# A change to a kernel

A Trainium2 kernel in raw Bass. Each change is traced through the code before it is run; then its result is given, and at the end why.

## The inputs

The reference program's inputs, by name, type and shape:

~~~text
L0_attn_x: float32 [8, 512, 256]
L0_attn_wq: float32 [64, 256]
L0_attn_wk: float32 [64, 256]
L0_attn_wv: float32 [64, 256]
L0_attn_wo: float32 [256, 64]
L0_ffn_gate_w: float32 [8, 256]
L0_ffn_wg: float32 [8, 256, 352]
L0_ffn_wu: float32 [8, 256, 352]
L0_ffn_wd: float32 [8, 352, 256]
L0_ffn_swg: float32 [256, 704]
L0_ffn_swu: float32 [256, 704]
L0_ffn_swd: float32 [704, 256]
L1_attn_Wq: float32 [256, 256]
L1_attn_bq: float32 [256]
L1_attn_Wk: float32 [256, 256]
L1_attn_bk: float32 [256]
L1_attn_Wv: float32 [256, 256]
L1_attn_bv: float32 [256]
L1_attn_Wp: float32 [256, 256]
L1_attn_bp: float32 [256]
L1_ffn_W1: float32 [8, 256, 1024]
L1_ffn_W2: float32 [8, 1024, 256]
L1_ffn_Wg: float32 [256, 8]
L1_ffn_bg: float32 [8]
~~~

## The kernel

This version passes the check below. Parts that the changes do not touch are left out, as marked.

~~~python
from contextlib import ExitStack
import concourse.bass as bass
from concourse import mybir
F32 = mybir.dt.float32
F32R = mybir.dt.float32r
BF16 = mybir.dt.bfloat16
I32 = mybir.dt.int32
ALU = mybir.AluOpType
ACT = mybir.ActivationFunctionType
AX = mybir.AxisListType
P = 128
B, N, E = 8, 512, 256
TPB = N // P
NT = B * TPB
EC = E // P
D0 = 64
NX = 8
TOP0, TOP1 = 2, 1
INTER = 352
SI = 704
HID = 1024
NBLK0 = NT * TOP0 + NX - 1
NBLK1 = NT * TOP1 + NX - 1
H, DH = 16, 16
G = 4
SLOT = 64
EPS = 1e-5
MASKED = -3.0e38
class Lane:
    def __init__(self, sem):
        self.sem, self.count, self.todo, self.seen = sem, 0, [], {}
    def wait(self, *marks):
        for sem, value in marks:
            if self.seen.get(sem.name, 0) < value:
                self.seen[sem.name] = value
                self.todo.append(lambda e, sem=sem, value=value: e.wait_ge(sem, value))
    def do(self, emit):
        self.todo.append(emit)
    def mark(self, emit):
        self.count += 1
        self.todo.append(lambda e: emit(e).then_inc(self.sem, 1))
        return (self.sem, self.count)
    def dma(self, channel, emit):
        channel[1] += 16
        self.todo.append(lambda e: emit(e).then_inc(channel[0], 16))
        return (channel[0], channel[1])
class Ring:
    def __init__(self, slots, readers=None):
        self.slots, self.readers, self.at = slots, {} if readers is None else readers, 0
        self.taken = set()
    def take(self, lane):
        slot = self.slots[self.at % len(self.slots)]
        self.at += 1
        assert slot not in self.taken, slot
        self.taken.add(slot)
        for part in slot if isinstance(slot, tuple) else (slot,):
            lane.wait(*self.readers.get(part, ()))
        return slot
    def give(self, slot, *marks):
        self.taken.remove(slot)
        for part in slot if isinstance(slot, tuple) else (slot,):
            self.readers[part] = marks
def pipeline(n, steps):
    for t in range(n + len(steps) - 1):
        for k in reversed(range(len(steps))):
            if 0 <= t - k < n:
                steps[k](t - k)
def build(nc, a, out):
    ctx = ExitStack()
    with ctx:
        def sb(name, shape, dt=F32):
            return ctx.enter_context(nc.sbuf_tensor(name, shape, dt))
        def sem(name):
            return ctx.enter_context(nc.semaphore(name))
        def channel(name):
            return [sem(name), 0]
        X = sb("X", [P, NT, E])
        ARENA = 32768
        arena_at = nc.sbuf_base
        arena = sb("arena", [P, ARENA])
        def over(name, word, shape, dt):
            return nc.alloc_sbuf_tensor_at(name, shape, dt, offset=arena_at + 4 * word)
        q_rows = over("q_rows", 0, [P, 2, TPB, H * SLOT], F32R)
        k_rows = over("k_rows", 8192, [P, TPB, H * SLOT], F32R)
        qT = over("qT", 12288, [P, H // 2, N], F32R)
        kT = over("kT", 16384, [P, H // 2, N], F32R)
        work = sb("work", [P, 8192])
        ident = sb("ident", [P, P])
        before = sb("before", [P, P])
# ... lines 90 to 115 left out
        normed = [nc.dram_tensor(f"normed{l}", [NT * P, E], F32, kind="Internal").ap() for l in range(2)]
        resid = nc.dram_tensor("resid", [NT * P, E], F32, kind="Internal").ap()
        results = nc.dram_tensor("results", [NBLK0 * P, E], F32, kind="Internal").ap()
        psum = ctx.enter_context(nc.psum_tensor("psum", [P, 8, 512], F32))
        bank_readers = {}
        def banks(slots):
            return Ring(slots, bank_readers)
        block = ctx.enter_context(nc.Block())
        pe, act, dve, pool, sp = (Lane(sem(f"s_{n}")) for n in ("pe", "act", "dve", "pool", "sp"))
# ... lines 125 to 135 left out
        def carve(t, at, *shape):
            n = 1
            for s in shape:
                n *= s
            v = t[:, at:at + n]
            names = "abcd"[:len(shape)]
            if len(shape) > 1:
                v = v.rearrange(f"p ({' '.join(names)}) -> p {' '.join(names)}",
                                **{k: s for k, s in zip(names, shape)})
            return v
        wu0 = carve(arena, 0, NX, EC, 2 * INTER)
        DC = 3
        IC = [P, P, INTER - 2 * P]
        wd0 = carve(arena, 11264, NX, DC, E)
        sgu = carve(arena, 17408, EC, 2, SI)
        SC = [P] * 5 + [SI - 5 * P]
        sdn = carve(arena, 20224, len(SC), E)
        xnT_all = carve(arena, 21760, B, EC, N)
        w_qkv = carve(arena, 30720, EC, 3 * E)
# ... lines 155 to 163 left out
        pool.do(lambda e: e.memset(minus_half[:, :], -0.5))
        made = pool.mark(lambda e: e.memset(ident[:, :], 0.0))
        pool.wait(made)
        k_ident = pool.mark(lambda e: e.affine_select(
            out=ident[:, :], in_=ident[:, :], compare_op=ALU.not_equal, fill=1.0, base=0,
            pattern=[[-1, P]], channel_multiplier=1))
        pool.do(lambda e: e.memset(ones[:, :], 1.0))
        pool.do(lambda e: e.memset(mask[:, :], 0.0))
        made = pool.mark(lambda e: e.memset(before[:, :], 1.0))
        pool.wait(made)
        pool.do(lambda e: e.affine_select(out=before[:, :], in_=before[:, :], compare_op=ALU.is_gt, fill=0.0,
                                          base=0, pattern=[[1, P]], channel_multiplier=-1))
# ... lines 176 to 181 left out
        dve.do(lambda e: e.tensor_copy(count[:, :], iota_i[:, :]))
        made = pool.mark(lambda e: e.iota(token_of[:, 0, 0:1], [[1, 1]], base=0, channel_multiplier=1))
        dve.wait(made)
        dve.do(lambda e: e.tensor_copy(row_no[:, :], token_of[:, 0, 0:1]))
        made = dve.mark(lambda e: e.memset(restart[:, :, :], 1.0))
        dve.wait(made)
        dve.do(lambda e: e.memset(restart[:, :, 0:1], 0.0))
        dve.do(lambda e: e.tensor_scalar(blk_first[:, :], blk_no[:, 0:NT], float(P), None, ALU.mult))
# ... lines 190 to 193 left out
        for b in range(B):
            k_x.append(sp.dma(c_x[b], lambda e, b=b: e.dma_start(X[:, b * TPB:(b + 1) * TPB, :], x_in[:, b, :, :])))
        act.dma(c_wa, lambda e: e.dma_start(w_kv, a["wkvT"].rearrange("(c p) n -> p c n", p=P)))
        act.dma(c_wa, lambda e: e.dma_start(w_q, a["wqT"].rearrange("(c p) n -> p c n", p=P)))
# ... lines 198 to 217 left out
        def norm_stats(b):
            for t in range(b * TPB, (b + 1) * TPB):
                tile_stats(t)
            norm_scale(b)
        def tile_stats(t):
            dve.wait(k_resid[t])
            k_stats[t] = dve.mark(lambda e: e.bn_stats(stats[:, t % (2 * TPB), :], X[:, t, :]))
        def norm_scale(b):
            ts = range(b * TPB, (b + 1) * TPB)
            dve.wait(k_stats[ts[-1]])
            for t in ts:
                m = dve.mark(lambda e, t=t: e.bn_aggr(mv[:, t, :], stats[:, t % (2 * TPB), :]))
            dve.wait(m)
            s = slice(b * TPB, (b + 1) * TPB)
            m = dve.mark(lambda e: e.tensor_scalar(veps[:, s], mv[:, s, 1], EPS, None, ALU.add))
            pool.wait(m)
            k_rstd[b] = pool.mark(lambda e: e.tensor_tensor(rstd[:, s], veps[:, s], minus_half[:, s], ALU.pow))
        def norm_apply(t, dst):
            dve.wait(k_rstd[t // TPB])
            return dve.mark(lambda e: e.tensor_scalar(dst, X[:, t, :], mv[:, t, 0:1], rstd[:, t:t + 1],
                                                      ALU.subtract, ALU.mult))
        xn_ring = Ring([0, 1])
        a_banks = tr_banks = banks([6, 7])
        xnT_ring = Ring([0, 1])
        def norm_batch(b, ring):
            s = ring.take(dve)
            for t in range(TPB):
                m = norm_apply(b * TPB + t, xn[:, s, t, :])
            return s, m
        def keep_normed(l, b, s, k):
            sp.wait(k)
            return sp.dma(c_norm_out[s], lambda e: e.dma_start(
                normed[l].rearrange("(b t p) c -> p b t c", p=P, t=TPB)[:, b, :, :], xn[:, s, :, :]))
        def transpose_batch(s, k_xn, dst, ring_of_banks, ring, *others):
            pe.wait(k_ident, k_xn)
            marks = []
            for c in range(EC):
                bk = ring_of_banks.take(pe)
                for t in range(TPB):
                    emit = lambda e, bk=bk, t=t, c=c: e.transpose(
                        psum[:, bk, t * P:(t + 1) * P], xn[:, s, t, c * P:(c + 1) * P], ident[:, :])
                    m = pe.mark(emit) if t == TPB - 1 else pe.do(emit)
                lane = (act, dve)[c]
                lane.wait(m)
                if c == 0:
                    k = act.mark(lambda e, bk=bk, c=c: e.activation(dst[:, c, :], psum[:, bk, :], ACT.Copy))
                else:
                    k = dve.mark(lambda e, bk=bk, c=c: e.tensor_copy(dst[:, c, :], psum[:, bk, :]))
                ring_of_banks.give(bk, k)
                marks.append(k)
            ring.give(s, m, *others)
            return marks
# ... lines 270 to 274 left out
        scale = (3.0 / D0) ** 0.5
        kv_readers, en_readers, ew_readers = (Ring([0, 1]) for _ in range(3))
        qT_readers = Ring([0, 1, 2, 3])
        def a_norm(b):
            st[b]["xn"] = norm_batch(b, xn_ring)
        def a_turn(b):
            s, k = st[b]["xn"]
            xs = xnT_ring.take(act)
            dve.wait(*xnT_ring.readers.get(xs, ()))
            st[b]["xnT"] = xs, transpose_batch(s, k, xnT[:, xs, :, :], tr_banks, xn_ring)
        def a_qkv(b):
# ... lines 286 to 288 left out
            for t in range(TPB):
                for c in range(EC):
                    emit = lambda e, t=t, c=c: e.matmul(
                        psum[:, bk, t * P:(t + 1) * P], xnT[:, xs, c, t * P:(t + 1) * P], w_kv[:, c, :],
                        start=(c == 0), stop=(c == EC - 1))
                    m = pe.mark(emit) if (t, c) == (TPB - 1, EC - 1) else pe.do(emit)
            s = kv_readers.take(act)
            act.wait(m)
# ... lines 297 to 300 left out
            for c in range(EC):
                emit = lambda e, c=c: e.matmul(psum[0:D0, bq, :], w_q[:, c, :], xnT[:, xs, c, :],
                                               start=(c == 0), stop=(c == EC - 1))
                m = pe.mark(emit) if c else pe.do(emit)
            xnT_ring.give(xs, m)
            qs = qT_readers.take(dve)
# ... lines 307 to 310 left out
        def a_energy(b):
# ... lines 312 to 314 left out
            for t in range(TPB):
                emit = lambda e, t=t: e.matmul(psum[0:D0, bk, 0:D0], kv_sb[:, s, t, D0:2 * D0], kv_sb[:, s, t, 0:D0],
                                               start=(t == 0), stop=(t == TPB - 1))
                m = pe.mark(emit) if t == TPB - 1 else pe.do(emit)
            kv_readers.give(s, m)
            q = en_readers.take(act)
# ... lines 321 to 324 left out
        def a_fold(b):
            s, k = st[b]["en"]
            pe.wait(k)
            bk = a_banks.take(pe)
            m = pe.mark(lambda e: e.matmul(psum[0:D0, bk, 0:E], en_sb[0:D0, s, :], w_o, start=True, stop=True))
            en_readers.give(s, m)
            q = ew_readers.take(act)
            act.wait(m)
            k = act.mark(lambda e: e.activation(ew_sb[0:D0, q, :], psum[0:D0, bk, 0:E], ACT.Copy, scale=scale))
            a_banks.give(bk, k)
            st[b]["ew"] = q, k
        def a_out(b):
# ... lines 337 to 339 left out
            for h in range(TPB // 2):
                bk = a_banks.take(pe)
                for u in range(2):
                    t = 2 * h + u
                    emit = lambda e, t=t, u=u, bk=bk: e.matmul(
                        psum[:, bk, u * E:(u + 1) * E], qT_sb[0:D0, qs, t * P:(t + 1) * P], ew_sb[0:D0, s, :],
                        start=True, stop=True)
                    m = pe.mark(emit) if u else pe.do(emit)
                t0 = b * TPB + 2 * h
                dve.wait(m)
# ... lines 350 to 356 left out
        def gate(l, b, src, ks, ring):
            pe.wait(k_wa, *ks)
            bk = ring.take(pe)
            for t in range(TPB):
                for c in range(EC):
                    emit = lambda e, t=t, c=c: e.matmul(
                        psum[:, bk, t * NX:(t + 1) * NX], src[:, c, t * P:(t + 1) * P], w_gate[:, l, c, :],
                        start=(c == 0), stop=(c == EC - 1))
                    m = pe.mark(emit) if (t, c) == (TPB - 1, EC - 1) else pe.do(emit)
            dve.wait(m)
            k = dve.mark(lambda e: e.tensor_copy(
# ... lines 368 to 370 left out
        def m_norm(b):
            s, k = norm_batch(b, xn_ring)
            st[b]["xn2"] = s, k, keep_normed(0, b, s, k)
        def m_turn(b):
            s, k, kept = st[b]["xn2"]
            st[b]["kept"] = kept
            st[b]["xnT_all"] = transpose_batch(s, k, xnT_all[:, b, :, :], tr_banks, xn_ring, kept)
        def m_gate(b):
            st[b]["gate"] = gate(0, b, xnT_all[:, b, :, :], st[b]["xnT_all"], a_banks)[1]
        found = {}
        def route(l, k_logits, ring, at):
            top, nblk = (TOP0, TOP1)[l], (NBLK0, NBLK1)[l]
            names = ["lg", "sc", "eq", "cand", "hot0", "hot1", "tot", "incl", "slot"]
            v = {n: carve(work, at + 256 * i, NT, NX) for i, n in enumerate(names[:8])}
# ... lines 385 to 387 left out
            def step(emit):
                m = dve.mark(emit)
                dve.wait(m)
                return m
            dve.wait(k_logits, k_const, k_bias)
            if l == 0:
# ... lines 394 to 405 left out
                yield
            else:
                step(lambda e: e.tensor_tensor(v["sc"], logits[:, :, :], each(b_gate[:, :]), ALU.add))
                yield
# ... lines 410 to 424 left out
            if top == 2:
# ... lines 426 to 437 left out
                chosen = v["eq"]
            else:
                chosen = v["hot0"]
            pe.wait(k)
# ... lines 442 to 460 left out
                cmp, blk_first[:, :].rearrange("p (o t) -> p o t", o=1).broadcast_to([P, NX, NT]),
                incl[:, :, NT - 1:NT].broadcast_to([P, NX, NT]), ALU.is_lt))
            yield
            step(lambda e: e.tensor_reduce(n_x, cmp, AX.X, ALU.add))
            yield
            step(lambda e: e.tensor_scalar(n_x, n_x, 1.0, None, ALU.max))
            yield
            upto = small[:, 9, 0:NX]
            step(lambda e: e.tensor_tensor_scan(upto, ones[:, 0:NX], n_x, 0.0, ALU.mult, ALU.add))
            yield
            first = small[:, 10, 0:NX]
            step(lambda e: e.tensor_tensor(first, upto, n_x, ALU.subtract))
            yield
            step(lambda e: e.tensor_scalar(first, first, float(P), None, ALU.mult))
            yield
            step(lambda e: e.tensor_tensor(tot, tot, first.rearrange("p (x o) -> p x o", o=1).broadcast_to([P, NX, NT]),
                                           ALU.add))
            yield
            slot = carve(work, at + 256 * 7, NT, NX)
            k = step(lambda e: e.tensor_tensor(slot, rank, tot.rearrange("p x t -> p t x"), ALU.add))
            yield
            ring.give(k_bank, k)
            for j in range(top):
                step(lambda e, j=j: e.tensor_tensor(v["cand"], slot, v[f"hot{j}"], ALU.mult))
                yield
                step(lambda e: e.tensor_reduce(sm(11), v["cand"], AX.X, ALU.add))
                yield
                k_slot = step(lambda e, j=j: e.tensor_copy(slot_of[:, (0, TOP0)[l] + j, :], sm(11)))
                yield
            ends = carve(work, at, nblk, NX)
            step(lambda e: e.tensor_tensor(
                ends, blk_no[:, 0:nblk].rearrange("p (b o) -> p b o", o=1).broadcast_to([P, nblk, NX]),
                upto.rearrange("p (o x) -> p o x", o=1).broadcast_to([P, nblk, NX]), ALU.is_ge))
            yield
            which = carve(work, at + 256 * 3, nblk)
            step(lambda e: e.tensor_reduce(which, ends, AX.X, ALU.add))
            yield
            k_expert = step(lambda e: e.tensor_scalar(blk_expert[:, l, 0:nblk], which, float(NX - 1), None, ALU.min))
            yield
            found["slot", l], found["expert", l] = k_slot, k_expert
        def invert(l, ring, at, kept):
            top, nblk = (TOP0, TOP1)[l], (NBLK0, NBLK1)[l]
            CH = 4
            hot_r = [carve(work, at + i * CH * P // 2, CH * P // 2).bitcast(BF16)
                     .rearrange("p (t r) -> p t r", t=CH) for i in range(2)]
            at_b = at + CH * P
            nb = CH * 3 * nblk // 2
            hot_b = [carve(work, at_b + i * nb, nb).bitcast(BF16)
                     .rearrange("p (t k b) -> p t k b", t=CH, k=3) for i in range(2)]
            part = small[:, 0:4, :]
            bk = ring.take(pe)
            piece = Ring([0, 1])
            k_slot = found["slot", l]
            dve.wait(*kept)
            last = (top - 1, NT // CH - 1)
            for j in range(top):
                col = (0, TOP0)[l] + j
                dve.wait(k_slot)
                ints = [part[:, i, :].bitcast(I32) for i in range(2)]
                dve.do(lambda e, col=col: e.tensor_scalar(ints[0], slot_of[:, col, :], P - 1, None, ALU.bitwise_and))
                k = dve.mark(lambda e, col=col: e.tensor_scalar(ints[1], slot_of[:, col, :], P.bit_length() - 1, None,
                                                                ALU.arith_shift_right))
                dve.wait(k)
                k = dve.mark(lambda e: e.tensor_copy(part[:, 2:4, :], part[:, 0:2, :].bitcast(I32)))
                dve.wait(k)
                for q in range(NT // CH):
                    s = piece.take(dve)
                    ts = slice(q * CH, (q + 1) * CH)
                    spread = lambda v, n: v.rearrange("p (t o) -> p t o", o=1).broadcast_to([P, CH, n])
                    repeat = lambda v: v.rearrange("p (o n) -> p o n", o=1).broadcast_to([P, CH, v.shape[1]])
                    dve.do(lambda e, s=s, ts=ts: e.tensor_tensor(
                        hot_r[s], repeat(count[:, :]), spread(part[:, 2, ts], P), ALU.is_equal))
                    k = dve.mark(lambda e, s=s, ts=ts: e.tensor_tensor(
                        hot_b[s][:, :, 2, :], repeat(blk_no[:, 0:nblk]), spread(part[:, 3, ts], nblk), ALU.is_equal))
                    dve.wait(k)
                    kb = dve.mark(lambda e, s=s, ts=ts: e.tensor_tensor(
                        hot_b[s][:, :, 0, :], hot_b[s][:, :, 2, :], spread(count[:, ts], nblk), ALU.mult))
                    kc = dve.mark(lambda e, s=s: e.tensor_scalar(
                        hot_b[s][:, :, 1, :], hot_b[s][:, :, 2, :], row_no[:, 0:1], None, ALU.mult))
                    pe.wait(kc)
                    for t in range(CH):
                        first, final = (j, q, t) == (0, 0, 0), (j, q, t) == (*last, CH - 1)
                        emit = lambda e, s=s, t=t, first=first, final=final: e.matmul(
                            psum[:, bk, 0:3 * nblk], hot_r[s][:, t, :], hot_b[s][:, t, :, :].rearrange("p k b -> p (k b)"),
                            start=first, stop=final)
                        m = pe.mark(emit) if t == CH - 1 else pe.do(emit)
                    piece.give(s, m)
                    yield
            tile_no, row, taken = (psum[:, bk, i * nblk:(i + 1) * nblk] for i in range(3))
            f = [carve(work, at + i * P, nblk) for i in range(3)]
            dve.wait(m)
            k = dve.mark(lambda e: e.tensor_copy(f[0], row))
            dve.wait(k)
            k = dve.mark(lambda e: e.scalar_tensor_tensor(f[1], tile_no, float(P), f[0], ALU.mult, ALU.add))
            dve.wait(k)
            k_token = dve.mark(lambda e: e.tensor_copy(token_of[:, l, 0:nblk], f[1]))
            if l == 1:
                k = dve.mark(lambda e: e.scalar_tensor_tensor(f[2], taken, -float(2 * NT * P), f[1], ALU.mult, ALU.add))
                dve.wait(k)
                k = dve.mark(lambda e: e.tensor_scalar(f[2], f[2], float(2 * NT * P), None, ALU.add))
                dve.wait(k)
                k_token = dve.mark(lambda e: e.tensor_copy(token_out[:, :], f[2]))
            ring.give(bk, k_token)
            found["token", l] = k_token
        h_banks = banks([(2, 3), (4, 5)])
        y_banks = banks([(0, 1)])
        sil = carve(work, 5120, 2, N)
        aT_s = carve(work, 6656, 3, N)
        sil_ring, aT_ring = Ring([0, 1]), Ring([0, 1, 2])
        NC = len(SC)
        sh = {}
        def s_up(b, c):
            pe.wait(k_sh, *st[b]["xnT_all"])
            w = SC[c]
            pair = h_banks.take(pe)
            for u in range(2):
                for k in range(EC):
                    emit = lambda e, u=u, k=k: e.matmul(
                        psum[0:w, pair[u], :], sgu[:, k, u, c * P:c * P + w], xnT_all[:, b, k, :],
                        start=(k == 0), stop=(k == EC - 1))
                    m = pe.mark(emit) if k else pe.do(emit)
                if u == 0:
                    mg = m
            s = sil_ring.take(act)
            act.wait(mg)
            ka = act.mark(lambda e: e.activation(sil[0:w, s, :], psum[0:w, pair[0], :], ACT.Silu))
            q = aT_ring.take(dve)
            dve.wait(ka, m)
            kd = dve.mark(lambda e: e.tensor_tensor(aT_s[0:w, q, :], sil[0:w, s, :], psum[0:w, pair[1], :], ALU.mult))
            h_banks.give(pair, kd)
            sil_ring.give(s, kd)
            sh[b, c] = q, kd
        def s_down(b, c):
# ... lines 594 to 599 left out
            for t in range(TPB):
                emit = lambda e, t=t: e.matmul(
                    psum[:, ys[t // 2], (t % 2) * E:(t % 2 + 1) * E], aT_s[0:w, q, t * P:(t + 1) * P], sdn[0:w, c, :],
                    start=(c == 0 and t % 2 == 0), stop=(c == NC - 1 and t % 2 == 1), skip_group_check=True)
                m = pe.mark(emit) if t == TPB - 1 else pe.do(emit)
            aT_ring.give(q, m)
            if c == NC - 1:
# ... lines 607 to 614 left out
        def run(todo):
            for step in sorted(todo):
                for _, f, args in sorted(todo[step], key=lambda x: x[0]):
                    f(*args)
        def at(todo, step, rank, f, *args):
            todo.setdefault(step, []).append((rank, f, args))
        def load_attention_weights():
            sp.wait(*[m for marks in qT_readers.readers.values() for m in marks])
            sp.dma(c_wc, lambda e: e.dma_start(w_qkv, a["wqkvT"].rearrange("(c p) n -> p c n", p=P)))
            found["wc"] = sp.dma(c_wc, lambda e: e.dma_start(w_p, a["wpT"].rearrange("(c p) n -> p c n", p=P)))
        def find_rows(l, k_gate, ring, at_route, at_invert, kept):
            yield from route(l, k_gate, ring, at_route)
            yield from invert(l, ring, at_invert, kept)
        finder = []
        def find_some(n):
            if not finder:
                finder.append(find_rows(0, st[B - 1]["gate"], a_banks, 2048, 0, [st[b]["kept"] for b in (B - 2, B - 1)]))
            for _ in range(n):
                next(finder[0], None)
        ab = {}
        A_STEPS = [norm_stats, a_norm, a_turn, a_qkv, a_energy, a_fold, a_out, norm_stats, m_norm, m_turn, m_gate]
        PACE, LEAD = 3, 11
        for b in range(B):
            for k, f in enumerate(A_STEPS):
                at(ab, PACE * b + k, len(A_STEPS) - k, f, b)
            for c in range(NC):
                at(ab, LEAD + NC * b + c, 10, s_up, b, c)
                at(ab, LEAD + NC * b + c + 2, 0, s_down, b, c)
        routed_at = PACE * (B - 1) + len(A_STEPS)
        at(ab, routed_at, 20, load_attention_weights)
        for step in range(routed_at, LEAD + NC * B):
# ... lines 646 to 650 left out
        def load_rows(l, b, ring, xs, k_all):
            s = ring.take(pool)
            pool.wait(*k_all)
            return s, pool.dma(c_rows[s], lambda e: e.indirect_dma_start(
                out=xs[:, s, :], out_offset=None, in_=normed[l],
                in_offset=bass.IndirectOffsetOnAxis(ap=token_of[:, l, b:b + 1], axis=0)))
        def turn_rows(s, k, xs, xsT, bring, tring, ring):
            pe.wait(k)
            bk = bring.take(pe)
            for c in range(EC):
                emit = lambda e, c=c: e.transpose(psum[:, bk, c * P:(c + 1) * P], xs[:, s, c * P:(c + 1) * P], ident[:, :])
                m = pe.mark(emit) if c else pe.do(emit)
            ring.give(s, m)
            q = tring.take(act)
            act.wait(m)
            k = act.mark(lambda e: e.activation(xsT[:, q, :], psum[:, bk, 0:E], ACT.Copy))
            bring.give(bk, k)
            return q, k
        def keep_result(b, bk, m, y, y_ring, bring):
            s = y_ring.take(dve)
            dve.wait(m)
            k = dve.mark(lambda e: e.tensor_copy(y[:, s, :], psum[:, bk, 0:E]))
            bring.give(bk, k)
            sp.wait(k)
            k = sp.dma(c_res[s], lambda e: e.dma_start(results[b * P:(b + 1) * P, :], y[:, s, :]))
            y_ring.give(s, k)
            return k
        def experts0():
# ... lines 679 to 682 left out
            aT = carve(work, 6848, 2, DC * P)
            rx, rt, ry, rh, ra = Ring([0, 1, 2]), Ring([0, 1]), Ring([0, 1, 2]), Ring([0, 1]), Ring([0, 1])
            t_banks, u_banks, o_banks = banks([4, 5]), banks([(0, 1), (2, 3)]), banks([6, 7])
            it = [dict() for _ in range(NBLK0)]
            k_done = {}
            all_normed = [k_token] + [st[b]["kept"] for b in (B - 2, B - 1)]
            def load(b):
                if b < 3:
                    pool.wait(k_resid[NT - 1])
                it[b]["xs"] = load_rows(0, b, rx, xs, all_normed)
            def turn(b):
                if b == 0:
                    act.wait(k_resid[NT - 1])
                it[b]["xsT"] = turn_rows(*it[b]["xs"], xs, xsT, t_banks, rt, rx)
# ... lines 697 to 700 left out
                def emit_up(e):
                    x = e.value_load(blk_expert[0:1, 0, b:b + 1], min_val=0, max_val=NX - 1)
                    for u in range(2):
                        for c in range(EC):
                            m = e.matmul(psum[:, pair[u], 0:INTER], xsT[:, q, c * P:(c + 1) * P],
                                         wu0[:, bass.ds(x, 1), c, u * INTER:(u + 1) * INTER],
                                         start=(c == 0), stop=(c == EC - 1))
                    return m
# ... lines 709 to 717 left out
            def turn_h(b):
# ... lines 719 to 721 left out
                for c in range(DC):
                    emit = lambda e, c=c: e.transpose(psum[0:IC[c], bk, c * P:(c + 1) * P],
                                                      hsil[:, s, c * P:c * P + IC[c]], ident[:, :])
                    m = pe.mark(emit) if c == DC - 1 else pe.do(emit)
                rh.give(s, m)
                q = ra.take(dve)
# ... lines 728 to 736 left out
                def emit_down(e):
                    x = e.value_load(blk_expert[0:1, 0, b:b + 1], min_val=0, max_val=NX - 1)
                    for c in range(DC):
                        m = e.matmul(psum[:, bk, 0:E], aT[0:IC[c], q, c * P:(c + 1) * P],
                                     wd0[0:IC[c], bass.ds(x, 1), c, :], start=(c == 0), stop=(c == DC - 1))
                    return m
# ... lines 743 to 745 left out
                k_done[b % 3] = keep_result(b, bk, m, y, ry, o_banks)
            pipeline(NBLK0, [load, lambda b: None, turn, up, turn_h, down])
            return list(k_done.values()), it[NBLK0 - 1]["done"]
        k_res0, k_experts0 = experts0()
        def fetch(t, j):
            s = got_ring.take(pool)
            pool.wait(*k_res0)
            k = pool.dma(c_gath[s], lambda e: e.indirect_dma_start(
                out=c_got[:, s, :], out_offset=None, in_=results,
                in_offset=bass.IndirectOffsetOnAxis(ap=slot_of[:, j, t:t + 1], axis=0)))
            got[t, j] = s, k
        def add_fetched(t, j):
            s, k = got[t, j]
            dve.wait(k, k_resid[t])
            k = dve.mark(lambda e: e.scalar_tensor_tensor(
                X[:, t, :], c_got[:, s, :], top_w[:, j, t:t + 1], X[:, t, :], ALU.mult, ALU.add))
            got_ring.give(s, k)
            k_resid[t] = k
        got, got_ring = {}, Ring([0, 1])
        ROWS_S, ROWS_T = 3 * DH, 3 * DH + 2
        NG = H // G
        q_rowsv = q_rows[:, :, :, :].rearrange("p s t (h f) -> p s t h f", f=SLOT)
        k_rowsv = k_rows[:, :, :].rearrange("p t (h f) -> p t h f", f=SLOT)
        v32 = carve(arena, 20480, 2, TPB, H, 2 * DH)
        pT = carve(arena, 24576, 4, G, 3 * P)
        qk = carve(work, 4096, 2, 2 * E)
        masked = carve(work, 5120, 2 * 3 * P // 2).bitcast(BF16).rearrange("p (s n) -> p s n", s=2)
        masked_ring = Ring([0, 1])
        oT = carve(work, 5632, N)
        o = carve(work, 6144, TPB, E)
        oT2 = carve(work, 7168, EC, N)
        mx = small[:, 0:4, :].rearrange("p a b -> p (a b)").rearrange("p (s t h) -> p s t h", s=2, t=TPB)
        rec = small[:, 4, 0:TPB * G].rearrange("p (t g) -> p t g", t=TPB)
        s_banks = banks([0, 1, 2, 3, 4, 5, 6])
        O_BANK = banks([7])
        qkv_ring, pT_ring = Ring([0, 1]), Ring([0, 1, 2, 3])
        q_ring, k_ring, v_ring = Ring([0, 1]), Ring([0]), Ring([0, 1])
        o_ring, oT_ring, oT2_ring, rec_ring = (Ring([0]) for _ in range(4))
        ct = [dict() for _ in range(B)]
        un = [dict() for _ in range(B * NG)]
        def window(i):
            return max(i - 1, 0) * P, min(i + 2, TPB) * P
        pool.wait(k_experts0)
        act.wait(k_experts0)
        dve.wait(k_experts0)
        pool.do(lambda e: e.memset(v32, 0.0))
        pool.do(lambda e: e.memset(q_rows[:, :, :, :].bitcast(F32), 0.0))
        k_pads = pool.mark(lambda e: e.memset(k_rows[:, :, :].bitcast(F32), 0.0))
        pool.wait(k_pads)
        pool.do(lambda e: e.memset(v32[:, :, :, :, DH:DH + 1], 1.0))
        k_pads = pool.mark(lambda e: e.memset(k_rowsv[:, :, :, ROWS_S:ROWS_T].bitcast(F32), 1.0))
        act.wait(k_pads)
        dve.wait(k_pads)
        def c_norm(b, *tiles):
            if tiles[0] == 0:
                ct[b]["xn_slot"] = xn_ring.take(dve)
            s = ct[b]["xn_slot"]
            for t in tiles:
                k = norm_apply(b * TPB + t, xn[:, s, t, :])
            ct[b]["xn"] = s, k
        def c_turn(b):
            s, k = ct[b]["xn"]
            pool.wait(k, k_bias)
            t0 = b * TPB
            kb = pool.mark(lambda e: e.tensor_tensor(
                X[:, t0:t0 + TPB, :], X[:, t0:t0 + TPB, :],
                b_p[:, :].rearrange("p (o c) -> p o c", o=1).broadcast_to([P, TPB, E]), ALU.add))
            for t in range(TPB):
                k_resid[t0 + t] = kb
            xs = xnT_ring.take(act)
            dve.wait(*xnT_ring.readers.get(xs, ()))
            ct[b]["xnT"] = xs, transpose_batch(s, k, xnT[:, xs, :, :], s_banks, xn_ring)
        def c_qkv(b, t):
            xs, ks = ct[b]["xnT"]
            pe.wait(k_wc, *ks)
            if t == 0:
                ct[b]["q"], ct[b]["k"], ct[b]["v"] = q_ring.take(act), k_ring.take(act), v_ring.take(dve)
                dve.wait(*q_ring.readers.get(ct[b]["q"], ()), *k_ring.readers.get(0, ()))
            qs, vs = ct[b]["q"], ct[b]["v"]
            bqk, bv = s_banks.take(pe), s_banks.take(pe)
            for bk, n0, n1 in ((bqk, 0, 2 * E), (bv, 2 * E, 3 * E)):
                for c in range(EC):
                    emit = lambda e, bk=bk, n0=n0, n1=n1, c=c: e.matmul(
                        psum[:, bk, 0:n1 - n0], xnT[:, xs, c, t * P:(t + 1) * P], w_qkv[:, c, n0:n1],
                        start=(c == 0), stop=(c == EC - 1))
                    m = pe.mark(emit) if c else pe.do(emit)
                if bk == bqk:
                    mqk = m
            if t == TPB - 1:
                xnT_ring.give(xs, m)
            s = qkv_ring.take(dve)
            dve.wait(mqk, k_bias)
            k = dve.mark(lambda e: e.tensor_tensor(qk[:, s, :], psum[:, bqk, :], b_qkv[:, 0:2 * E], ALU.add))
            s_banks.give(bqk, k)
            dve.wait(m)
            heads = lambda v: v.rearrange("p (h d) -> p h d", d=DH)
            kv_done = dve.mark(lambda e: e.tensor_tensor(
                v32[:, vs, t, :, 0:DH], heads(psum[:, bv, 0:E]), heads(b_qkv[:, 2 * E:3 * E]), ALU.add))
            s_banks.give(bv, kv_done)
            q_in, k_in = heads(qk[:, s, 0:E]), heads(qk[:, s, E:2 * E])
            parts = lambda v: v[:, :, 0:3 * DH].rearrange("p h (s d) -> p h s d", d=DH)
            twice = lambda v: v.rearrange("p h (o d) -> p h o d", o=1).broadcast_to([P, H, 2, DH])
            qv, kv = parts(q_rowsv[:, qs, t, :, :]), parts(k_rowsv[:, t, :, :])
            act.wait(k)
            act.do(lambda e: e.activation(qv[:, :, 0:3:2, :], twice(q_in), ACT.Copy))
# ... lines 851 to 853 left out
        def c_low(b, t):
            s, q_in, k_in, qv, kv, ka = ct[b]["hi", t]
            dve.wait(ka)
            dve.do(lambda e: e.tensor_tensor(qv[:, :, 1, :], q_in, qv[:, :, 0, :].bitcast(F32), ALU.subtract))
            kd = dve.mark(lambda e: e.tensor_tensor(kv[:, :, 2, :], k_in, kv[:, :, 0, :].bitcast(F32), ALU.subtract))
            qkv_ring.give(s, ka, kd)
            ct[b]["rows"] = ka, kd
        def rows_to_cols(src, p, dst, lane):
            bk = s_banks.take(pe)
            for t in range(TPB):
                emit = lambda e, t=t: e.transpose(psum[:, bk, t * P:(t + 1) * P], src(t).bitcast(F32), ident[:, :])
                m = pe.mark(emit) if t == TPB - 1 else pe.do(emit)
            lane.wait(m)
            if lane is act:
                k = act.mark(lambda e: e.activation(dst[:, p, :], psum[:, bk, :], ACT.Copy))
            else:
                k = dve.mark(lambda e: e.tensor_copy(dst[:, p, :], psum[:, bk, :]))
            s_banks.give(bk, k)
            return m, k
        def u_cols(u, of, i):
# ... lines 874 to 876 left out
            pe.wait(*ct[b]["rows"])
            lane = act if of == "k" else dve
            lane.wait(*cols_readers.get(g, ()))
            if of == "k":
                m, k = rows_to_cols(lambda t: k_rows[:, t, p * P:(p + 1) * P], p, kT, lane)
                if p == H // 2 - 1:
                    k_ring.give(ct[b]["k"], m)
            else:
                m, k = rows_to_cols(lambda t: q_rows[:, qs, t, p * P:(p + 1) * P], p, qT, lane)
            un[u].setdefault("cols", []).append(k)
        cols_readers = {}
        def u_scores(u, i, hd):
# ... lines 889 to 894 left out
            m = pe.mark(lambda e: e.matmul(
                psum[:, bk, 0:w], qT[r:r + ROWS_S, p, i * P:(i + 1) * P], kT[r:r + ROWS_S, p, lo:hi],
                start=True, stop=True))
            js = masked_ring.take(dve)
# ... lines 899 to 905 left out
        def u_maxima(u):
            b, g = divmod(u, NG)
            qs = ct[b]["q"]
            m_in = mx[:, b % 2, :, G * g:G * g + G]
            rows_of = q_rowsv[:, qs, :, G * g:G * g + G, :]
            dve.wait(un[u]["mx"])
            k = dve.mark(lambda e: e.tensor_scalar(rows_of[:, :, :, ROWS_S], m_in, -1.0, None, ALU.mult))
            dve.wait(k)
            k = dve.mark(lambda e: e.scalar_tensor_tensor(
                rows_of[:, :, :, ROWS_S + 1], m_in, -1.0, rows_of[:, :, :, ROWS_S].bitcast(F32), ALU.mult, ALU.subtract))
            un[u]["maxima"] = k
        def u_cols_again(u, i):
            b, g = divmod(u, NG)
            p = 2 * g + i
            qs = ct[b]["q"]
            pe.wait(un[u]["maxima"])
            m, k = rows_to_cols(lambda t: q_rows[:, qs, t, p * P:(p + 1) * P], p, qT, act)
            if p == H // 2 - 1:
                q_ring.give(qs, m)
            un[u].setdefault("cols2", []).append(k)
        def u_exp(u, j, hd):
            b, g = divmod(u, NG)
# ... lines 928 to 935 left out
            m = pe.mark(lambda e: e.matmul(
                psum[:, bk, 0:w], kT[r:r + ROWS_T, p, j * P:(j + 1) * P], qT[r:r + ROWS_T, p, lo:hi],
                start=True, stop=True))
            act.wait(m)
# ... lines 940 to 956 left out
        def u_values(u, j):
# ... lines 958 to 965 left out
            for hh in range(G):
                emit = lambda e, hh=hh: e.matmul(
                    psum[32 * hh:32 * hh + 32, bk, lo:hi], v32[:, vs, j, G * g + hh, :], pT[:, s, hh, 0:hi - lo],
                    start=(j == 0), stop=(j == TPB - 1), skip_group_check=True)
                m = pe.mark(emit) if hh == G - 1 else pe.do(emit)
            pT_ring.give(s, m)
            if j == TPB - 1:
# ... lines 973 to 979 left out
        def u_out(u):
# ... lines 981 to 983 left out
            for t in range(TPB):
                emit = lambda e, t=t: e.transpose(psum[:, bk, t * P:(t + 1) * P], oT[:, t * P:(t + 1) * P], ident[:, :])
                m = pe.mark(emit) if t == TPB - 1 else pe.do(emit)
            oT_ring.give(0, m)
            if g == 0:
# ... lines 989 to 991 left out
            dve.wait(m)
            k = dve.mark(lambda e: e.reciprocal(rec, v[:, :, :, DH]))
            dve.wait(k)
            k = dve.mark(lambda e: e.tensor_tensor(
                o[:, :, G * DH * g:G * DH * (g + 1)].rearrange("p t (h d) -> p t h d", h=G), v[:, :, :, 0:DH],
                rec.rearrange("p t (h i) -> p t h i", i=1).broadcast_to([P, TPB, G, DH]), ALU.mult))
            s_banks.give(bk, k)
            rec_ring.give(0, k)
            ct[b]["o"] = k
        def c_project(b, c):
# ... lines 1002 to 1005 left out
            for t in range(TPB):
                emit = lambda e, t=t: e.transpose(
                    psum[:, bk, t * P:(t + 1) * P], o[:, t, c * P:(c + 1) * P], ident[:, :])
                m = pe.mark(emit) if t == TPB - 1 else pe.do(emit)
            act.wait(m)
            k = act.mark(lambda e: e.activation(oT2[:, c, :], psum[:, bk, :], ACT.Copy))
# ... lines 1012 to 1015 left out
        def c_residual(b, half):
            pe.wait(ct[b]["oT2"])
            bk = s_banks.take(pe)
            for t in (2 * half, 2 * half + 1):
                for c in range(EC):
                    emit = lambda e, t=t, c=c: e.matmul(
                        psum[:, bk, (t % 2) * E:(t % 2 + 1) * E], oT2[:, c, t * P:(t + 1) * P], w_p[:, c, :],
                        start=(c == 0), stop=(c == EC - 1))
                    m = pe.mark(emit) if t % 2 and c else pe.do(emit)
            t0 = b * TPB + 2 * half
            dve.wait(m, k_resid[t0])
            k = dve.mark(lambda e: e.tensor_tensor(
                X[:, t0:t0 + 2, :].rearrange("p t c -> p (t c)"), X[:, t0:t0 + 2, :].rearrange("p t c -> p (t c)"),
                psum[:, bk, :], ALU.add))
            s_banks.give(bk, k)
            k_resid[t0] = k_resid[t0 + 1] = k
            if half == 0:
                return
            oT2_ring.give(0, m)
            ct[b]["projected"] = (m,)
            sp.wait(k)
            ct[b]["stored"] = sp.dma(c_resid, lambda e: e.dma_start(
                resid.rearrange("(b t p) c -> p b t c", p=P, t=TPB)[:, b, :, :], X[:, b * TPB:(b + 1) * TPB, :]))
        def d_norm(b, *tiles):
            c_norm(b, *tiles)
            if tiles[-1] == TPB - 1:
                s, k = ct[b]["xn"]
                ct[b]["xn4"] = s, k, keep_normed(1, b, s, k)
        def d_turn(b):
            s, k, ct[b]["kept"] = ct[b]["xn4"]
            xs = xnT_ring.take(act)
            dve.wait(*xnT_ring.readers.get(xs, ()))
            ct[b]["xnT4"] = xs, transpose_batch(s, k, xnT[:, xs, :, :], s_banks, xn_ring, ct[b]["kept"])
        def d_gate(b):
            xs, ks = ct[b]["xnT4"]
            m, ct[b]["gate"] = gate(1, b, xnT[:, xs, :, :], ks, s_banks)
            xnT_ring.give(xs, m)
        k_w = {}
        def load_expert(x):
            sp.wait(*arena_free(x))
            sp.dma(c_w1[x], lambda e: e.dma_start(w1[:, x, :, :], a["w1"][x].rearrange("(c p) n -> p c n", p=P)))
            k_w[x] = sp.dma(c_w1[x], lambda e: e.dma_start(w2[:, x, :, :], a["w2"][x].rearrange("(c p) n -> p c n", p=P)))
        def arena_free(x):
            if x < 2:
                return q_ring.readers[x]
            if x == 2:
                return k_ring.readers[0]
            if x in (3, 4):
                return cols_readers[NG - 1]
            return v_ring.readers[0] + v_ring.readers[1] + (ct[B - 1]["projected"] if x == NX - 1 else ())
        NU = B * NG
        cc = {}
        LOW = -2
        R_COLS, R_EXP, R_VAL, R_AGAIN, D_AGAIN, R_OUT, R_PROJ, D_PROJ, R_QKV = 0.7, 0.5, 1.8, 1.9, 1, 2.7, 1.7, 1, 2.6
        PRE = 4 * NG
        for b in range(B):
            s0 = (b - 1) * PRE - 1
            for i in range(TPB * TOP0):
                t, j = b * TPB + i // TOP0, i % TOP0
                at(cc, s0 - 1 + i, 9, fetch, t, j)
                at(cc, s0 + i, 8, add_fetched, t, j)
                if j == TOP0 - 1:
                    at(cc, s0 + i, 8.5, tile_stats, t)
            at(cc, s0 + 7, 9, norm_scale, b)
            at(cc, s0 + 8, 7, c_norm, b, 0, 1)
            at(cc, s0 + 9, 7, c_norm, b, 2, 3)
            at(cc, s0 + 10, 1.6, c_turn, b)
            for t in range(TPB):
                at(cc, s0 + 11 + t, R_QKV, c_qkv, b, t)
                at(cc, s0 + 12 + t, LOW, c_low, b, t)
        for u in range(NU):
            b, g = divmod(u, NG)
            for n, (of, i) in enumerate((("k", 0), ("k", 1), ("q", 0), ("q", 1))):
                at(cc, 4 * u - 2, n + R_COLS, u_cols, u, of, i)
            for i in range(TPB):
                for hd in range(G):
                    at(cc, 4 * u + i, hd, u_scores, u, i, hd)
                    at(cc, 4 * (u + 1) + i + 1, hd + R_EXP, u_exp, u, i, hd)
                at(cc, 4 * (u + 1) + i + 3, R_VAL, u_values, u, i)
            at(cc, 4 * (u + 1), -1, u_maxima, u)
            for i in range(2):
                at(cc, 4 * (u + 1), R_AGAIN + i * D_AGAIN, u_cols_again, u, i)
            at(cc, 4 * (u + 1) + 7, R_OUT, u_out, u)
            if g == NG - 1:
                s1 = 4 * (u + 1) + 8
                for c in range(EC):
                    at(cc, s1, R_PROJ + D_PROJ * c, c_project, b, c)
                for half in range(TPB // 2):
                    at(cc, s1 + 1, R_PROJ + D_PROJ * half, c_residual, b, half)
                for t in range(TPB):
                    at(cc, s1 + 1 + t // 2, 8, tile_stats, b * TPB + t)
                at(cc, s1 + 2, 9, norm_scale, b)
                at(cc, s1 + 3, 7, d_norm, b, 0, 1)
                at(cc, s1 + 4, 7, d_norm, b, 2, 3)
                at(cc, s1 + 5, 1.6, d_turn, b)
                at(cc, s1 + 5, 9, d_gate, b)
        end = 4 * NU
        at(cc, end - 4, 10, load_expert, 2)
        at(cc, end - 12, 10, load_expert, (B - 2) % 2)
        at(cc, end + 1, 10, load_expert, (B - 1) % 2)
        for x in (3, 4):
            at(cc, end + 5, 10, load_expert, x)
        for x in (5, 6, 7):
            at(cc, end + 10, 10, load_expert, x)
        run(cc)
        for _ in find_rows(1, ct[B - 1]["gate"], s_banks, 4096, 0, [ct[b]["kept"] for b in (B - 2, B - 1)]):
            pass
        k_expert1, k_token1 = found["expert", 1], found["token", 1]
        def experts1():
# ... lines 1125 to 1129 left out
            y = carve(work, 6400, 3, E)
            rx, rt, rh, ra, rr, ry = (Ring(list(range(n))) for n in (3, 2, 2, 2, 4, 3))
            x_banks, u_banks, t_banks, o_banks = banks([6]), banks([(0, 1), (2, 3)]), banks([(4, 5)]), banks([7])
            it = [dict() for _ in range(NBLK1)]
            k_done = {}
            kept = [k_token1, k_expert1, ct[B - 1]["stored"]] + [ct[b]["kept"] for b in (B - 2, B - 1)]
            HC = HID // P
            def load(b):
                it[b]["xs"] = load_rows(1, b, rx, xs, kept)
            def load_residual(b):
                s = rr.take(pool)
                it[b]["xr"] = s, pool.dma(c_xrow[s], lambda e: e.indirect_dma_start(
                    out=xr[:, s, :], out_offset=None, in_=resid,
                    in_offset=bass.IndirectOffsetOnAxis(ap=token_of[:, 1, b:b + 1], axis=0)))
            def turn(b):
                it[b]["xsT"] = turn_rows(*it[b]["xs"], xs, xsT, x_banks, rt, rx)
# ... lines 1146 to 1149 left out
                def emit_up(e):
                    x = e.value_load(blk_expert[0:1, 1, b:b + 1], min_val=0, max_val=NX - 1)
                    for u in range(2):
                        for c in range(EC):
                            m = e.matmul(psum[:, pair[u], :], xsT[:, q, c * P:(c + 1) * P],
                                         w1[:, bass.ds(x, 1), c, u * N:(u + 1) * N],
                                         start=(c == 0), stop=(c == EC - 1))
                    return m
# ... lines 1158 to 1165 left out
            def turn_h(b):
# ... lines 1167 to 1169 left out
                for c in range(HC):
                    emit = lambda e, c=c: e.transpose(psum[:, pair[c // 4], (c % 4) * P:(c % 4 + 1) * P],
                                                      h[:, s, c * P:(c + 1) * P], ident[:, :])
                    m = pe.mark(emit) if c % 4 == 3 else pe.do(emit)
                    if c == 3:
                        m0 = m
# ... lines 1176 to 1187 left out
                def emit_down(e):
                    x = e.value_load(blk_expert[0:1, 1, b:b + 1], min_val=0, max_val=NX - 1)
                    for c in range(HC):
                        m = e.matmul(psum[:, bk, 0:E], hT[:, q, c * P:(c + 1) * P], w2[:, bass.ds(x, 1), c, :],
                                     start=(c == 0), stop=(c == HC - 1))
                    return m
# ... lines 1194 to 1207 left out
            pipeline(NBLK1, [load, lambda b: None, lambda b: (turn(b), load_residual(b)), up, turn_h, down])
            return list(k_done.values())
        sp.wait(*experts1())
        @block.tensor
        def _(e):
            for f in pe.todo:
                f(e)
        @block.scalar
        def _(e):
            for f in act.todo:
                f(e)
        @block.vector
        def _(e):
            for f in dve.todo:
                f(e)
        @block.gpsimd
        def _(e):
            for f in pool.todo:
                f(e)
        @block.sync
        def _(e):
            for f in sp.todo:
                f(e)
def kernel(**inputs):
# ... lines 1232 to 1250 left out
    aps = {k[3:]: nc.dram_tensor(k, v.shape, mybir.dt.from_np(v.dtype), kind="ExternalInput").ap()
           for k, v in arrays.items()}
    out = nc.dram_tensor("out", arrays["in_x"].shape, F32, kind="ExternalOutput").ap()
# ... lines 1254 to 1256 left out
~~~

## The check

Each version is built for the chip and then run in the instruction-level simulator with its race detector on. The run must end, and the outputs must be finite and agree with the reference within bounds. A version can fail by a data race, a semaphore race, a deadlock, NaN or inf, wrong values, a read of memory that it has not written, or a refusal by the build. The simulator fills memory that was never written with NaN and refuses most reads of bytes that still belong to an earlier tile. The race detector takes semaphore waits and drains, with what follows from them, as order. Queue order serves between TensorE's matmuls and transposes, except in the row-tile case below; on another engine it does not order a compute instruction's write after an earlier compute instruction's read, whatever the distance. It also counts as data races, when nothing orders them, two engines on one PSUM bank and 32-partition quadrant, reads included; two matmuls from different row tiles of one tiling mode into one bank and quadrant; and two Pool instructions in which different Q7 cores both read or both write the same 16 partitions, the cores being counted from each operand's start partition. A wait on an engine's compute instruction covers its earlier compute instructions. Most reads of SBUF or PSUM bytes last written under another tensor's name are refused, padding included.

## Change 1, to the kernel above

~~~diff
--- before.py
+++ after.py
@@ -1065,8 +1065,8 @@
             return v_ring.readers[0] + v_ring.readers[1] + (ct[B - 1]["projected"] if x == NX - 1 else ())
         NU = B * NG
         cc = {}
-        LOW = -2
-        R_COLS, R_EXP, R_VAL, R_AGAIN, D_AGAIN, R_OUT, R_PROJ, D_PROJ, R_QKV = 0.7, 0.5, 1.8, 1.9, 1, 2.7, 1.7, 1, 2.6
+        LOW = 1.2
+        R_COLS, R_EXP, R_VAL, R_AGAIN, D_AGAIN, R_OUT, R_PROJ, D_PROJ, R_QKV = 0.7, 0.5, 0.8, 1.9, 1, 2.7, 1.7, 1, 2.6
         PRE = 4 * NG
         for b in range(B):
             s0 = (b - 1) * PRE - 1
~~~

### Trace

1. Hunk 1, first line: `LOW` goes from -2 to 1.2. It is the rank of `c_low(b, t)` at step `s0 + 12 + t`. `c_low` writes part 1 of `q_rows` and part 2 of `k_rows` on VectorE, gives the `qkv_ring` slot and sets `ct[b]["rows"]`. Second line: `R_VAL` goes from 1.8 to 0.8. It is the rank of `u_values` at step `4*(u+1)+i+3`, which touches `pT`, `v32`, bank 7 and `pT_ring`. No shape, size or semaphore changes. Only the emission order changes.

2. Numbers: H=16 and G=4 give NG=4, so PRE=16 and `s0 = 16*(b-1) - 1 = 16b - 17`. `run` sorts each step's entries by rank, lowest first. `c_qkv(b,t)` is at step 16b-6+t, rank 2.6. `c_low(b,t)` is at 16b-5+t, rank 1.2.

3. Does `qkv_ring` (two slots) still turn? `c_qkv(b,0)` takes at 16b-6. `c_low(b,0)` gives at 16b-5 rank 1.2, before `c_qkv(b,1)` at rank 2.6. The last give is at 16b-2. At most one slot is held at a time, so `assert slot not in self.taken` is not met.

4. Does `u_values` at rank 0.8 hurt `pT_ring`? `u_exp(u,j,·)` runs at 4(u+1)+j+1 with ranks 0.5 to 3.5, and `u_values(u,j)` two steps later. By then all four heads of j are emitted. Slots j, j+1 and j+2 can be held together at rank 0.5, which is three of four. The move from 1.8 to 0.8 gives the slot earlier. The takes and marks inside are left out. For bank 7, j=3 of unit u is at 4u+10 and j=0 of unit u+1 is at 4u+11, so the units keep their order. `u_out(u)` is at 4u+11 rank 2.7, after j=3. No fault shows here.

5. Who reads what `c_low` writes? `u_cols` for unit u is at step 4u-2, ranks 0.7, 1.7, 2.7 and 3.7 for k0, k1, q0 and q1. For u=4b that is step 16b-2. `c_low(b,3)` is at 16b-5+3 = 16b-2, rank 1.2. Before the change its rank -2 put it ahead of all four; now k0 at 0.7 is emitted ahead of it.

6. Which marks does k0 wait on? `pe.wait(*ct[b]["rows"])` is evaluated at emission. The latest assignment `ct[b]["rows"] = ka, kd` then comes from `c_low(b,2)` at step 16b-3. These marks cover tiles 0 to 2. k0's `rows_to_cols` transposes `k_rows[:, t, p*P:(p+1)*P]` for t = 0..3. Tile 3's low part comes from `tensor_tensor(kv[:, :, 2, :], ...)` on VectorE over all H heads, so whichever p applies the bytes overlap, at offsets 32..47 of each 64-word head slot.

7. Does another wait close this in the first batch? For b=0 the step is -2. There are no unit -1 scores, exps or values. Emission there is k0, `c_low(0,3)`, k1, q0, q1, then b=1's `fetch` at rank 9. VectorE's low write for tile 3 comes after k0 in emission, so no mark taken by TensorE before k0 can cover it. Bank marks in `s_banks.take(pe)` come from earlier evacuations and cannot name it either. `ident` and the pads do not touch it.

8. Is the write at least held behind the read? `c_low` does `dve.wait(ka)`, and that `ka` is ScalarE's mark from `c_qkv(0,3)` at step -3. k0's evacuation is on the `act` lane at step -2, so `ka` precedes it and says nothing about the transposes. `u_cols` with `of == "k"` gives VectorE no wait on TensorE in its printed lines; three setup lines are left out. The TensorE read and the VectorE write of tile 3 are ordered in neither direction.

9. Later batches: at 16b-2 the previous unit's `u_scores` runs with hd=1 at rank 1, between 0.7 and 1.2. Its VectorE wait is in left-out lines and may put the write behind the read. k0 would then certainly copy a stale or zero low part into `kT`, a values fault. It comes after batch 0's race.

10. Could k0 read never-written bytes? `k_rows` is cleared by Pool, with `k_pads` waited for on `act` and `dve`, so the bytes hold zeros. That suspicion closes.

11. Ranking: on every schedule, batch 0's first k transpose reads tile 3 of `k_rows` with no order against the VectorE low-part write. Stale key columns follow, but the unordered pair is met first. `R_VAL` adds no visible fault. The forecast is a data race in SBUF.

Verdict before the run: it fails with a data race (chance of passing: 3 in 100).

### Result

The version failed with a data race.

~~~text
RaceCondition: Single-core race (core 0)
WRITE(k_rows_50) without proper synchronization with prior op READ(k_rows_50) which is PE instruction #1674, but this WRITE is only synchronized with PE instructions through #1668.
Prior Instruction I-6577 :  PE Matmult out=[dt.float32@psum_set+1920:[[4096, 128], [1, 128]]] in=[dt.float32@ident_set:[[128, 128], [1, 128]], dt.float32@k_rows_50_set+3072:[[4096, 128], [1, 128]]] start_tensor_calc=True stop_tensor_calc=True is_transpose=True tile_size=(128, 128) tile_position=(0, 0)  update:S[s_pe]++1
Current Instruction I-16033 : ACT Activation out=[dt.float32r@k_rows_50_set+3072:[[4096, 128], [64, 16], [1, 32]]] in=[dt.float32@work_set+4864:[[8192, 128], [16, 16], [0, 2], [1, 16]], 0, 1, 0] func=ActivationFunctionType.Copy  update:S[s_act]++1
~~~

## Trying a fix

Step 6 found it: k0's wait stops at tile 2. The message catches ScalarE's high write of tile 3 (`+3072`, from `qk` slot 1), synchronized through #1668, `mqk` of `c_qkv(0,3)`; two V matmuls and four transposes reach #1674. `LOW` must stay below `R_COLS` = 0.7.

~~~diff
--- before.py
+++ after.py
@@ -1066,5 +1066,5 @@
         NU = B * NG
         cc = {}
-        LOW = 1.2
+        LOW = 0.6
         R_COLS, R_EXP, R_VAL, R_AGAIN, D_AGAIN, R_OUT, R_PROJ, D_PROJ, R_QKV = 0.7, 0.5, 0.8, 1.9, 1, 2.7, 1.7, 1, 2.6
         PRE = 4 * NG
~~~

At step 16b-2, `c_low(b,3)` at 0.6 now precedes k0 at 0.7, so `ct[b]["rows"]` carries tile 3's ScalarE and VectorE marks. That covers high and low writes before the transposes. `c_low` still follows ranks 0 and 0.5, and `R_VAL` stays 0.8. `qkv_ring` still gives before the next `c_qkv`; `pT_ring` holds at most three of four slots. The remaining risk is a second fault in left-out lines. Chance of passing: 93 in 100.

The patched version passed the check.

The run confirms that the reported race is gone and no second fault shows; it was not run on a chip. The patch cures the fault and keeps `R_VAL` = 0.8. It gives up `c_low` after `u_values` and the second head's scores. "must stay below" is too strong: a tie works, since `run` sorts stably and `c_low` is added first. Raising `R_COLS` to 1.2 is another place, not run. Reading #1668 as `mqk` is inferred from the count. "at most three of four" rests partly on left-out lines of `u_exp`. The emission of ScalarE's key write and its mark `ka` is in left-out lines of `c_qkv`; the message shows the write, and that `ka` covers it is inferred.

## Why change 1 failed

The rule that decides, from the check, is that a read and a write on two engines need a semaphore order. `LOW = -2` gave it: `c_low(b, 3)` stored tile 3's marks before any `u_cols` of that step read `ct[b]["rows"]`. A chip would be harmed too: the Trainium skill's architecture page says engines synchronize only through semaphores, so `kT` can take old bytes (not run).

The trace in hindsight. Steps 5 and 6 decided it: rank 0.7 before 1.2, and `rows` holding marks of tiles 0 to 2 only. Step 11 names the wrong pair as the one met first ("the unordered pair is met first", said of the VectorE low-part write). Steps 7 and 8 followed only that write and overlooked that the missing `ka` also leaves ScalarE's write unordered; by the code the low-part race is real, but it was not reported. Step 9's stale columns in later batches rest partly on left-out lines and are not run. The patched version has neither race, since `c_low(b, 3)` is emitted first. The `pT_ring` part of step 4 also rested on left-out lines.

To carry over. When emission ranks change, check that the producer's last call stores its marks before a consumer reads them from a dictionary, and test every write those marks cover, including writes emitted earlier on other engines.
